# A change to a kernel

A Trainium2 kernel in raw Bass. Each change is traced through the code before it is run; then its result is given, and at the end why.

## The inputs

From the reference program:

~~~python
kernel_name = 'mk_cond_seq_d2_seqx_r4_29cc88'
~~~

The reference program's inputs, by name, type and shape:

~~~text
x: float32 [2, 1024, 288]
cond_1152: float32 [2, 288]
L0_cond_P: float32 [288, 64]
L0_cond_W: float32 [2016, 288]
L0_cond_b: float32 [2016]
L1_cond_qkv_w: float32 [288, 864]
L1_cond_qkv_b: float32 [864]
L1_cond_proj_w: float32 [288, 288]
L1_cond_proj_b: float32 [288]
L1_cond_fc1_w: float32 [288, 1152]
L1_cond_fc1_b: float32 [1152]
L1_cond_fc2_w: float32 [1152, 288]
L1_cond_fc2_b: float32 [288]
L1_cond_ada_w: float32 [288, 1728]
L1_cond_ada_b: float32 [1728]
~~~

## The kernel

This version passes the check below. Parts that the changes do not touch are left out, as marked.

~~~python
from contextlib import ExitStack
import concourse.bass as bass
from concourse import mybir
F32 = mybir.dt.float32
F16 = mybir.dt.float16
ALU = mybir.AluOpType
ACT = mybir.ActivationFunctionType
AX = mybir.AxisListType
B, T, D = 2, 1024, 288
R = 64
H, DH = 16, 18
MLP = 4 * D
P = 128
NT = B * T // P
# ... lines 15 to 25 left out
def build(nc, x, c, pmat, wskew, bskew, qkv_w, qkv_b, proj_w, proj_b, fc1_w, fc1_b, fc2_w, fc2_b, ada_w, ada_b, out):
    with ExitStack() as ctx:
        def sb(name, shape, dt=F32):
            return ctx.enter_context(nc.sbuf_tensor(name, shape, dt))
        def sem(name):
            return ctx.enter_context(nc.semaphore(name))
        psum = ctx.enter_context(nc.psum_tensor("psum", [P, 8, 512], F32))
        bank = [psum[:, i, :] for i in range(8)]
        X = sb("X", [P, NT, D])
# ... lines 35 to 63 left out
        ident = sb("ident", [P, P])
# ... lines 65 to 67 left out
        scratch = sb("scratch", [P, 9320])
        used = [0]
        def part(rows, *dims):
            n = 1
            for d in dims:
                n *= d
            a = scratch[0:rows, used[0]:used[0] + n]
            used[0] += n
            if len(dims) == 2:
                a = a.rearrange("p (a b) -> p a b", a=dims[0])
            if len(dims) == 3:
                a = a.rearrange("p (a b c) -> p a b c", a=dims[0], b=dims[1])
            return a
        VR = part(WROWS, 2, B, WTILES)
        BR = part(WROWS, WTILES)
        ADAB = part(1, 6 * D)
        below = part(P, R + 2)
# ... lines 85 to 91 stand in the diff
        CT = part(P, 3, B)
        SC = part(P, 3, 3, B)
        GA = part(P, 2 * R + 2)
        RI = part(P, R + 2)
# ... lines 96 to 102 stand in the diff
        UP = part(R, B, R)
        NEGI = part(P, R)
        XX = part(P, 2 * R)
        YY = part(P, 2, 2 * R)
        T1 = part(P, R)
        NTs = part(P, R)
        SHT = part(P, 3, 4)
        SH = part(P, 3 * D)
        o = 4 * 2112
        assert used[0] <= o
        GATEB = scratch[0:1, o:o + 2 * D].rearrange("p (g n) -> p g n", g=2)
        SC32 = scratch[:, o + 2 * D:o + 2 * D + 96].rearrange("p (b n) -> p b n", b=3)
        ST = sb("ST", [P, 2, 8, NT])
        MV = sb("MV", [P, 2, NT, 2])
        BN = sb("BN", [P, 2, 6])
        MX = sb("MX", [P, NCH, 64])
# ... lines 119 to 144 left out
        GB2 = scratch[:, 8704:8704 + B * D].rearrange("p (b n) -> p b n", b=B)
        vd = nc.dram_tensor("skew_entries", [B, NSKEW], F32, kind="Internal").ap()
        values_d = nc.dram_tensor("value_rows", [2 * NCH, 8, 2, 16, D], F32, kind="Internal").ap()
        in_p, in_c, in_w, in_br, in_ada, in_adab = (sem(n) for n in ("in_p", "in_c", "in_w", "in_br", "in_ada", "in_adab"))
        in_b2, x_bias = sem("in_b2"), sem("x_bias")
        in_wq, in_wp, in_w1, in_w2 = (sem(n) for n in ("in_wq", "in_wp", "in_w1", "in_w2"))
        in_x = [sem(f"in_x{i}") for i in range(NCH)]
        consts = sem("consts")
        dense = sem("dense")
        pool_step = sem("pool_step")
        ct_clear = sem("ct_clear")
        silu_e = sem("silu_e")
        silu = sem("silu")
        row_psum = sem("row_psum")
        v_sum, v_all, v_out_done, up_clear, up_in = sem("v_sum"), sem("v_all"), sem("v_out_done"), sem("up_clear"), sem("up_in")
        gram = sem("gram")
# ... lines 161 to 167 stand in the diff
        diag, root, basis = sem("diag"), sem("root"), sem("basis")
        rot_psum, rot_sb, z_split = sem("rot_psum"), sem("rot_sb"), sem("z_split")
        delta_ready, x_rot = sem("delta_ready"), sem("x_rot")
        weights = sem("weights")
        folded = sem("folded")
        mod_part = sem("mod_part")
        bn_s, stats, root2, scales = sem("bn_s"), sem("stats"), sem("root2"), sem("scales")
        ht_ones, shift_cols, bias_rows = sem("ht_ones"), sem("shift_cols"), sem("bias_rows")
        xn_ready, tr_ready, t32_ready, cast_done, split_done = (
            sem(n) for n in ("xn_ready", "tr_ready", "t32_ready", "cast_done", "split_done"))
        qk_ready, qk_high, qk_low = sem("qk_ready"), sem("qk_high"), sem("qk_low")
        att_const = sem("att_const")
        col_ready, col_done = sem("col_ready"), sem("col_done")
        tail_ready, tail_act, tail_dve = sem("tail_ready"), sem("tail_act"), sem("tail_dve")
        v_copied = sem("v_copied")
        v_stored = [sem(f"v_stored{i}") for i in range(4)]
        v_in = [sem(f"v_in{i}") for i in range(2 * NCH)]
        mr_psum, mr_ready = sem("mr_psum"), sem("mr_ready")
        max_in = [sem(f"max_in{i}") for i in range(NCH)]
        mx_ready, mx_used = sem("mx_ready"), sem("mx_used")
        s_ready, exp_done = sem("s_ready"), sem("exp_done")
        pv_ready, o_sum, o_norm = (sem(n) for n in ("pv_ready", "o_sum", "o_norm"))
        proj_ready, proj_mul, x_mid = sem("proj_ready"), sem("proj_mul"), sem("x_mid")
        fc1_ready, gelu_sb, g_high, g_low = sem("fc1_ready"), sem("gelu_sb"), sem("g_high"), sem("g_low")
        fc2_ready, y_mul, y_ready = sem("fc2_ready"), sem("y_mul"), sem("y_ready")
        y_out = [sem(f"y_out{i}") for i in range(6)]
        xn_main = sem("xn_main")
        vg_clear, ot_ready, o_turned = sem("vg_clear"), sem("ot_ready"), sem("o_turned")
        PIV = [bank[0], bank[1]]
        SPREAD = [bank[2], bank[5]]
# ... lines 198 to 204 stand in the diff
        work = ["P'", (0, 0), (0, 1), (0, 2), (2, 0), (2, 1), (2, 2), (1, 0), (1, 1), (1, 2), (3, 0), (3, 1), (3, 2),
                "ada 0", "ada 1", "mod", "shift 0", (0, 3), (1, 3), "shift 1", "shift 2"]
        A_STEP = {"P'": 3, "ada 0": 1, "mod": 3, "ada 1": 1, "shift 0": 1, "shift 1": 1, "shift 2": 1}
        ZT_AT = 34
        ADA_ROWS = ((0, 1, 3, 4), (2, 5))
        FG = len(work) - 1
        NFILL = FG + 5
        XDONE = [work.index((i + 2, 2)) + 1 for i in range(2)]
        pieces = []
        for n, w in enumerate(work):
            pieces += [(n, p_) for p_ in range({"P'": 6, "mod": 3}.get(w, 3 if w[0] == "s" else 4 if w[0] == "a" else 6 if w[1] == 3 else 4))]
        last_piece = {n: i for i, (n, _) in enumerate(pieces)}
# ... lines 217 to 222 stand in the diff
            zt, shift = w in ((0, 3), (1, 3)), w[0] == "s"
            each = 1 if zt else A_STEP.get(w, 4)
            if zt:
                k = max(k, ZT_AT)
            if w == "shift 0":
                k += 1
            mine = [k + i // each for i in range(sum(1 for m, _ in pieces if m == n))]
            (thin if zt else silent if shift else short).update(mine)
            piece_at += mine
            k = mine[-1] + 1
        def skew_now(k):
            n = B * (k - 7) if k < 12 else 5 + k - 7
            return range(n, min(n + (2 if k < 12 else 1), B * WTILES)) if k >= 7 else range(0)
        V_END = 33
        NEXP = 3 + SQUARINGS
        LAST = max(piece_at[-1] + 3, EXP_AT + NEXP + 3, R + 1)
# ... lines 239 to 246 left out
        TRB = [bank[0], bank[1]]
        TR3 = [bank[0], bank[1], bank[4]]
        TR0 = [bank[0], bank[1], bank[7]]
        QB = [bank[7], bank[5], bank[6]]
        MXB, OB, PO = [bank[3], bank[4]], [bank[2], bank[7]], [bank[5], bank[6]]
        SB = [[bank[0], bank[1]], MXB]
        FB = [bank[2], bank[3], bank[4]]
        YB = [bank[5], bank[6]]
# ... lines 255 to 257 left out
        UB, CB = [bank[2], bank[5]], [bank[6], bank[7]]
# ... lines 259 to 266 left out
        for pr in range(2 * NCH - 1):
            for k, at in enumerate((6, 6, 7, 8, 9, 9, 10, 11)):
                slots.setdefault(6 * pr + at, []).append(len(jobs))
# ... lines 270 to 294 left out
        def operand(s_, c_, w, g, rows):
            b, u = divmod(s_, 16)
            pr, v = divmod(4 * u + g, 16)
            at = 16 * P * pr + P * v
            return QKT[b][R * c_:R * c_ + rows, w, at:at + P]
# ... lines 300 to 304 left out
        def _(sp):
            for b, (r0, n) in enumerate(BLK):
                sp.dma_start(PS[0:n, b, :], pmat[r0:r0 + n, :]).then_inc(in_p, 16)
# ... lines 308 to 312 left out
            for i in (0, 2, 1, 3):
                b, a = divmod(TPC * i, 8)
                sp.dma_start(X[:, TPC * i:TPC * i + TPC, :], x[b].rearrange("(p a) d -> p a d", a=8)[:, a:a + TPC, :]).then_inc(in_x[i], 16)
# ... lines 316 to 333 left out
            for i in range(0, R - 1, 2):
                at, rows = i * (2 * R - 1 - i) // 2, min(2, R - 1 - i)
                src = bass.AP(tensor=vd.tensor, offset=vd.offset + at, ap=[[R - 2 - i, rows], [NSKEW, B], [1, R - 1 - i]])
# ... lines 337 to 355 left out
            def max_row(n):
# ... lines 357 to 360 left out
                for c_ in range(2):
                    at = 32 * P * (n % 2)
                    row = QKT[n // 2][R * c_ + MROWS:R * c_ + MROWS + 1, 0, at:at + 32 * P]
# ... lines 364 to 374 left out
            for w in range(6, 2 * NCH):
                spread_values(w)
                max_row(w - 4)
            for t in range(NT):
                sp.wait_ge(y_ready, t + 1)
                sp.dma_start(out[t // 8].rearrange("(p a) d -> p a d", a=8)[:, t % 8, :], YT[:, t % 6, :]).then_inc(y_out[t % 6], 16)
            for j in range(6):
                sp.wait_ge(y_out[j], 16 * len(range(j, NT, 6)))
        @block.gpsimd
        def _(pool):
            steps = [0]
            def chain(ins):
                steps[0] += 1
                ins.then_inc(pool_step, 1)
                pool.wait_ge(pool_step, steps[0])
            pool.memset(CT[:, :, :], 0.0).then_inc(ct_clear, 1)
            chain(pool.memset(ident[:, :], 0.0))
            chain(pool.memset(below[:, :], -1.0))
            chain(pool.memset(GA[LOWER, :], 0.0))
            chain(pool.affine_select(out=ident[:, :], in_=ident[:, :], compare_op=ALU.not_equal, fill=1.0, base=0,
                                     pattern=[[-1, P]], channel_multiplier=1))
            for g in range(2):
                half = below[R * g:R * g + R, :]
                chain(pool.affine_select(out=half, in_=half, compare_op=ALU.is_gt, fill=0.0, base=LAG * g,
# ... lines 399 to 405 stand in the diff
                at = slice(R * g, R * g + R)
                chain(pool.tensor_scalar(NEGI[at, :], ident[at, at], -1.0, None, ALU.mult))
            pool.memset(UP[:, :, :], 0.0).then_inc(up_clear, 1)
            for g in range(2):
                for h in range(2):
                    chain(pool.tensor_copy(II[R * g:R * g + R, R * h:R * h + R], ident[R * g:R * g + R, R * g:R * g + R]))
            chain(pool.tensor_copy(order.rearrange("p (v m) -> p v m", v=16), ident.rearrange("p (m v) -> p v m", m=8)))
            chain(pool.tensor_copy(ident16[:, :], ident[:, :]))
            pool.memset(MOD[:, :, :, :], 0.0).then_inc(consts, 1)
            pool.wait_ge(consts, 2)
            chain(pool.memset(lowrow[:, :], 0.0))
            chain(pool.memset(lowrow[64:P, :], -1.0))
            chain(pool.affine_select(out=lowrow[96:P, :], in_=lowrow[96:P, :], compare_op=ALU.not_equal, fill=0.0, base=0,
                                     pattern=[[0, 1]], channel_multiplier=1))
            chain(pool.affine_select(out=lowrow[96:P, :], in_=lowrow[96:P, :], compare_op=ALU.not_equal, fill=0.0, base=-2,
                                     pattern=[[0, 1]], channel_multiplier=1))
# ... lines 422 to 426 left out
            for src, dst, n, s_, r in ((SWQ, WQ, 3 * D, in_wq, slice(0, 96)), (SW1, W1, MLP, in_w1, slice(0, 98))):
# ... lines 428 to 430 left out
                pool.tensor_tensor(dst[:, 2:4, :], src[:, 0:2, :], dst[:, 0:2, :], ALU.subtract).then_inc(weights, 1)
# ... lines 432 to 434 left out
                pool.tensor_tensor(dst[r, 4, :], src[r, 2, :], dst[r, 4, :], ALU.add).then_inc(weights, 1)
# ... lines 436 to 438 left out
            pool.tensor_tensor(W2[:, 1], SW2, W2[:, 0], ALU.subtract).then_inc(weights, 1)
            chain(pool.tensor_copy(TOK, ident[:, 0:8]))
            for j in range(1, 16):
                chain(pool.tensor_tensor(TOK, TOK, ident[:, 8 * j:8 * j + 8], ALU.add))
            for i in range(2):
# ... lines 444 to 446 left out
                pool.tensor_tensor(ZS[:, 1, cols], ZT[:, cols], ZS[:, 0, cols], ALU.subtract).then_inc(z_split, 1)
# ... lines 448 to 451 left out
            chain(pool.tensor_tensor(SWQ[rows, 2, :], SWQ[rows, 2, :], SH[rows, :], ALU.add))
            chain(pool.tensor_copy(WQ[rows, 4, :], SWQ[rows, 2, :]))
            chain(pool.tensor_scalar(WQ[rows, 4, :], WQ[rows, 4, :], lowrow[rows, :], None, ALU.mult))
            pool.tensor_tensor(WQ[rows, 4, :], WQ[rows, 4, :], SWQ[rows, 2, :], ALU.add).then_inc(bias_rows, 1)
            pool.wait_ge(bias_rows, 1)
            for i in range(TPC):
                a_, e = divmod(i, 2)
                hot = TOK.unsqueeze(1).broadcast_to([P, H, 8])
                chain(pool.tensor_scalar(HQ[:, a_, 0, :, e, HALVES:MROWS], hot, MASK[0], None, ALU.mult))
                chain(pool.tensor_scalar(HQ[:, a_, 1, :, e, HALVES:MROWS], hot, -MASK[1], MASK[1], ALU.mult, ALU.add))
# ... lines 462 to 464 left out
            def ones_rows(n):
                b = n // 2 if n < NCH else 0
                pool.tensor_copy(HT[96:P, n % 2, 4, :], batchrow[96:P, b:b + 1].broadcast_to([32, CH])).then_inc(ht_ones, 1)
# ... lines 468 to 477 left out
            for b in range(B):
                r = slice(0, 98)
                chain(pool.tensor_tensor(WPG[:, 0:2, :], SWP[:, 0:2, :], GATE0[:, b, :].unsqueeze(1).broadcast_to([P, 2, D]), ALU.mult))
                chain(pool.tensor_copy(WP[:, b, 0:2, :], WPG[:, 0:2, :]))
                pool.tensor_tensor(WP[:, b, 2:4, :], WPG[:, 0:2, :], WP[:, b, 0:2, :], ALU.subtract).then_inc(folded, 1)
# ... lines 483 to 485 left out
                pool.tensor_tensor(WP[r, b, 4, :], WPG[r, 2, :], WP[r, b, 4, :], ALU.add).then_inc(folded, 1)
# ... lines 487 to 502 left out
            for t in range(NT):
                pool.wait_ge(proj_mul, t + 1)
                pool.tensor_tensor(X[:, t, :], X[:, t, :], YT[:, t % 6, :], ALU.add).then_inc(x_mid, 1)
            for t in range(NT):
                pool.wait_ge(xn_main, TPC * (NCH + t // TPC) + t % TPC + 1)
                pool.wait_ge(g_low, NF * min(t // TPC + 1, TPC - 1) + 2 * (t % TPC) + 1)
                pool.tensor_tensor(X[:, t, :], X[:, t, :], GB2[:, t // 8, :], ALU.add).then_inc(x_bias, 1)
        @block.tensor
        def _(pe):
            def clock(out, left, cols):
                pe.matmul(out[:, 0:cols], left, left[:, 0:1].broadcast_to([P, cols]), start=True, stop=True)
            pe.wait_ge(dense, 1)
            for _ in range(PRELUDE):
                clock(FILL[1], XX[:, :], CH)
            pe.wait_ge(in_p, 48)
            for b, (r0, n) in enumerate(BLK):
# ... lines 519 to 526 stand in the diff
                if p_ == 0 and n >= 2:
                    pe.wait_ge(fill_done, n - 1)
                if work[n] == "P'":
                    h, b = divmod(p_, 3)
                    r0, k = BLK[b]
                    mm = pe.matmul(f[R * h:R * h + R, r0:r0 + k], PS[0:k, b, :], ident[0:k, 0:k], start=True, stop=True)
                elif work[n] == "mod":
                    if p_ == 0:
                        pe.wait_ge(fill_done, work.index("ada 0") + 1)
                    r0, k = BLK[p_]
                    mm = pe.transpose(f[0:k, P * p_:P * p_ + P], AD[:, 0, r0:r0 + k], ident[:, :])
                elif work[n][0] == "s":
                    w, k = int(work[n][-1]), BLK[p_][1]
                    if w + p_ == 0:
                        pe.wait_ge(shift_cols, 2)
                        pe.wait_ge(weights, 2)
# ... lines 543 to 556 left out
                elif work[n][1] < 3:
# ... lines 558 to 561 left out
                    mm = pe.transpose(f[0:k, P * p_:P * p_ + P], X[:, TPC * i + p_, r0:r0 + k], ident[:, :])
                else:
# ... lines 564 to 568 left out
                    for h in range(2):
                        c0 = CH * (i + 2 * h) + 2 * P * q
                        mm = pe.matmul(f[R * h:R * h + R, 2 * P * q:2 * P * (q + 1)], PS[0:k, b, :],
# ... lines 572 to 574 left out
            def gate(n):
                f = MISC
# ... lines 577 to 579 left out
                pe.matmul(f[:, 0:D], ident[0:R, row:row + 1].broadcast_to([R, P]), AD[0:R, 1, :], start=True, stop=True).then_inc(fill_ready, 1)
            def skew_matrix():
                pe.wait_ge(consts, 2)
                pe.wait_ge(up_in, 16 * (R // 2))
                pe.matmul(IIP, ident[:, :], II[:, :], start=True, stop=True)
                for b in range(B):
                    o_ = EXPM[R * b:R * b + R, 0:R]
                    pe.matmul(o_, ident[0:R, 0:R], UP[:, b, :], start=True, stop=False)
                    mm = pe.matmul(o_, UP[:, b, :], NEGI[UPPER, :], start=False, stop=True)
                mm.then_inc(skew_psum, 1)
            def exp_step(n):
                if n == 0:
                    pe.wait_ge(skew_ready, 2)
                pe.wait_ge(exp_sb, n + 1)
                src = YY[:, n % 2, :]
                for h in range(2):
                    cols = slice(R * h, R * h + R)
                    for b in range(B):
                        g = slice(R * b, R * b + R)
                        lhs = (XX if n < 3 else src)[g, R - R * h:2 * R - R * h]
                        mm = pe.matmul(EXPM[g, cols], lhs, src[g, cols], start=True, stop=True)
# ... lines 601 to 623 stand in the diff
                        pass
                    elif k in short or k in thin:
                        clock(out[0:32, :], ident[:, 0:32], SHORT if k in short else THIN)
                    else:
                        clock(out, ident[:, :], KEEP)
                if 0 <= k - EXP_AT - 2 < NEXP:
                    exp_step(k - EXP_AT - 2)
                for i, (n, p_) in enumerate(pieces):
                    if piece_at[i] == k:
                        filler(n, p_)
                if k == ROWS_AT:
                    pe.wait_ge(silu, 1)
                for i in range(2 * (k - ROWS_AT), 2 * (k - ROWS_AT) + 2):
                    if 0 <= i < 6:
                        b, kb = divmod(i, 3)
                        r0, n = BLK[kb]
                        mm = pe.matmul(SPREAD[b][:, r0:r0 + n], SC32[0:n, kb, b:b + 1].broadcast_to([n, P]), ident[0:n, 0:n],
                                       start=True, stop=True)
                        if i == 5:
                            pe.wait_ge(in_br, 16)
                            mm = pe.matmul(BRP, ident[0:WROWS, 0:WROWS], BR, start=True, stop=True)
# ... lines 645 to 648 left out
            def kept(t):
                if t == 1:
                    pe.wait_ge(fill_done, FG + 1)
                pe.matmul(XB[t][:, 0:D], ident[:, :], X[:, t, :], start=True, stop=False)
            for t in (0, 1, 3):
                kept(t)
            pe.wait_ge(basis, 2)
            pe.wait_ge(exp_sb, NEXP + 1)
            last = YY[:, NEXP % 2, :]
            for b in range(B):
                g = slice(R * b, R * b + R)
                mm = pe.matmul(EXPM[g, 0:R], last[g, R:2 * R], V2[g, :], start=True, stop=True)
            mm.then_inc(rot_psum, 1)
            pe.wait_ge(a_sign, R)
            kept(2)
            pe.wait_ge(rot_sb, 1)
            for b in range(B):
                g = slice(R * b, R * b + R)
                mm = pe.matmul(ROTP[g, 0:R], T1[g, :], V2[g, :], start=True, stop=True)
            mm.then_inc(rot_psum, 1)
            clock(PIV[1], ident[:, :], 2 * P)
            pe.wait_ge(rot_sb, 2)
            for b in range(B):
                g = slice(R * b, R * b + R)
                mm = pe.matmul(PIV[0][g, 0:D], NTs[g, :], PT2[g, :], start=True, stop=True)
            mm.then_inc(rot_psum, 1)
            clock(PIV[1], ident[:, :], 2 * P)
# ... lines 676 to 691 left out
            def turn(n, blocks=(0, 1, 2)):
# ... lines 693 to 695 left out
                for b in blocks:
# ... lines 697 to 705 left out
                    for j in range(TPC):
# ... lines 707 to 715 left out
                        if not attended:
                            mm = pe.transpose(f[0:rows, cols], XN[:, n % 2, j, r0:r0 + rows], ident[:, :])
                            continue
                        at = D * (TPC * (n - NCH) + j) + r0
                        if b < 2:
                            mm = pe.transpose(f[:, cols], stage[:, at:at + P], ident[:, :])
                        else:
                            for g in range(3):
                                mm = pe.matmul(f[32 * g:32 * g + 32, cols], stage[:, at:at + 32], ident[:, :], start=True, stop=True)
# ... lines 725 to 740 left out
            def max_turn(out, n):
                pe.wait_ge(mx_used, 8 * (n + 1))
                return pe.transpose(out[0:64, 0:P], MX[:, n, :], ident[:, :])
# ... lines 744 to 789 left out
            for _ in range(3):
                clock(PIV[1], ident[:, :], 2 * P)
            for t in range(TPC, TPC + 2):
                delta(t)
                clock(PIV[1], ident[:, :], 2 * P)
# ... lines 795 to 836 left out
            def turn_values(w):
# ... lines 838 to 841 left out
                for c_ in range(2):
                    pe.wait_ge(ot_ready, 2 * w + c_ + 1)
                    for q in range(4):
                        mm = pe.transpose(OB[c_][:, P * q:P * q + P], OT[c_][:, P * q:P * q + P], ident[:, :])
# ... lines 846 to 922 left out
        def _(act):
            act.wait_ge(in_c, 48)
            act.activation(SC[:, 0], CT[:, :, :], ACT.Exp, scale=-1.0).then_inc(silu_e, 1)
            def fill_out(n):
                act.wait_ge(fill_ready, n + 1)
                f = FILL[n % 2] if n <= FG else MISC
                if n > FG:
# ... lines 930 to 932 left out
                    cp = act.mul(GATE[:, b, :], f[:, 0:D], 1.0 / (FINE * FINE)) if g else act.mul(GATE0[:, b, :], f[:, 0:D], FINE)
                elif work[n] == "P'":
                    cp = act.copy(PT2[:, :], f[:, 0:D])
                elif work[n] == "mod":
                    act.wait_ge(consts, 2)
                    fv = f[:, 0:3 * P].rearrange("p (m v b) -> p v m b", m=3, v=4)[:, :, :, 0:B]
                    for rows, m in ((slice(0, P), slice(0, 2)), (slice(0, 32), slice(2, 3))):
                        for e in range(2):
                            cp = act.activation(SHT[rows, m, e:4:2], fv[rows, 0, m, :], ACT.Copy, scale=FINE)
                        cp.then_inc(shift_cols, 1)
                    for q in range(2):
                        cp = act.activation(MOD[:, q:4:2, 0:2, :], fv[:, q:4:2, 0:2, :], ACT.Copy, scale=FINE, bias=FINE * q)
                        for rep in range(3):
                            cp = act.activation(MOD[32 * rep:32 * rep + 32, q:4:2, 2, :], fv[0:32, q:4:2, 2, :], ACT.Copy, scale=FINE, bias=FINE * q)
                            if rep < 2 or q == 0:
                                cp.then_inc(mod_part, 1)
                elif work[n][0] == "s":
                    w = int(work[n][-1])
                    cp = act.activation(SH[96:P, D * w:D * w + D], f[96:P, 0:D], ACT.Copy, scale=1.0 / FINE)
                elif work[n][0] == "a":
                    g = int(work[n][-1])
                    rows = 32 * len(ADA_ROWS[g])
                    cp = act.copy(AD[0:rows, g, :], f[0:rows, 0:D])
                else:
                    i, b = work[n]
                    if b < 3:
                        k = BLK[b][1]
                        cp = act.copy(XT[0:k, b, CH * i:CH * i + CH], f[0:k, :])
                    else:
                        act.wait_ge(v_all, 1)
                        cp = act.mul(ZT[:, CH * i:CH * i + CH], f[:, :], 1.0 / RANGE)
                cp.then_inc(fill_done, 1)
# ... lines 965 to 971 stand in the diff
                for n, i in last_piece.items():
                    if piece_at[i] == k - 1:
                        fill_out(n)
                if k == EXP_AT:
                    act.wait_ge(skew_psum, 1)
                    for h in range(2):
                        act.mul(XX[:, R * h:R * h + R], EXPM[:, 0:R], (1 - 2 * h) * 2.0 ** -SQUARINGS).then_inc(skew_ready, 1)
            act.wait_ge(diag, 1)
            act.activation(dg[:, 2:3], dg[:, 0:1], ACT.Sqrt, scale=1.0).then_inc(root, 1)
            act.wait_ge(root, 4)
            act.mul(V2[LOWER, :], GA[UPPER, R:2 * R], dg[:, 5:6]).then_inc(basis, 1)
            def norm_root(q):
                l, t0, k = NORMS[q]
                act.wait_ge(stats, q + 1)
                act.activation(ST[:, l, 1, t0:t0 + k], ST[:, l, 0, t0:t0 + k], ACT.Sqrt).then_inc(root2, 1)
            def turn_out(n, l, blocks=(0, 1, 2)):
                if 2 <= n < NCH:
                    act.wait_ge(qk_ready, NQ * (n - 1))
                elif n < NCH + 2 and l is None:
                    act.wait_ge(o_turned, 2 * (UNITS // 4))
                elif NCH < n < 2 * NCH + 2:
                    act.wait_ge(proj_ready, TPC * (n - NCH - 1))
                elif n >= 2 * NCH + 2:
                    act.wait_ge(fc1_ready, NF * (n - 2 * NCH - 1))
                for b in blocks:
                    idx = 3 * n + b
                    act.wait_ge(tr_ready, idx + 1)
                    rows = 96 if b == 2 else P
                    batch = (n % NCH) // 2
                    src, high = (TR3[b] if l is None else TR0[b] if n == 0 else TRB[idx % 2])[0:rows, :], HT[0:rows, n % 2, 4 if b == 2 else b, :]
                    if l is None:
                        act.mul(high, src, FINE).then_inc(cast_done, 1)
                        continue
                    if l == 0:
                        act.activation(high, src, ACT.Copy, scale=MOD[0:rows, 1, b, batch:batch + 1]).then_inc(cast_done, 1)
# ... lines 1007 to 1010 left out
                    for dst, s_ in ((full, t32_ready), (high, cast_done)):
                        act.activation(dst, src, ACT.Identity, scale=MOD[0:rows, 2 * l + 1, b, batch:batch + 1],
                                       bias=MOD[0:rows, 2 * l, b, batch:batch + 1]).then_inc(s_, 1)
            def high(gu):
# ... lines 1015 to 1017 left out
                if w == 2:
# ... lines 1019 to 1021 left out
                    act.mul(SV[:, k % 4, :], UB[gu % 2][:, 0:D], 1.0 / (FINE * FINE)).then_inc(v_copied, 1)
# ... lines 1023 to 1029 left out
                act.mul(dst[:, :, 0:2, :] if w else dst[:, :, 0:3:2, :], src.unsqueeze(2).broadcast_to([P, H, 2, DH]),
                        QSCALE / (FINE * FINE)).then_inc(qk_high, 1)
            def job_out(i):
                act.wait_ge(col_ready, i + 1)
                src = CB[i % 2]
                if jobs[i][0] == "max":
                    act.mul(MRT[:, jobs[i][1], :], src[0:64, 0:P], 1.0 / MROW).then_inc(col_done, 1)
# ... lines 1037 to 1044 left out
            for t in range(TPC):
                act.wait_ge(bn_s, 2 * t + 1)
                act.copy(X[:, t, :], XB[t][:, 0:D]).then_inc(x_rot, 1)
# ... lines 1048 to 1067 left out
            def exponentials(s_):
# ... lines 1069 to 1071 left out
                act.activation(E[:, s_ % 2, :, :], psum[:, 3:5, :] if s_ > PAIRED and s_ % 2 else psum[:, 0:2, :], ACT.Exp, scale=DH ** -0.5 / (QSCALE * QSCALE)).then_inc(exp_done, 1)
# ... lines 1073 to 1079 left out
            for st in range(UNITS + 1):
                if st < UNITS:
                    exponentials(st)
                if st in ROWS_LATER:
                    act.wait_ge(mr_psum, ROWS_LATER[st] - 1)
                    act.mul(MRT[:, ROWS_LATER[st], :], ROWS_BANK[st][0:64, 0:P], 1.0 / MROW).then_inc(mr_ready, 1)
# ... lines 1086 to 1088 left out
            def product_out(t):
# ... lines 1090 to 1092 left out
                act.mul(YT[:, t % 6, :], QB[t % 3][:, 0:D], 1.0 / (FINE * FINE)).then_inc(proj_mul, 1)
            act.activation(primed[:, :], ones[:, 0:1], ACT.Sqrt)
# ... lines 1095 to 1104 left out
            act.activation(primed[:, :], ones[:, 0:1], ACT.Gelu)
            def gelu(n):
                for m in range(NF):
                    if m in TURN1_AT.get(n, ()):
                        turn_out(n + 1, 1, (TURN1_AT[n].index(m),))
                    if n == 2 * NCH + 1 and m == 2:
                        norm_root(NCH + 2)
                    idx = NF * (n - 2 * NCH) + m
                    act.wait_ge(fc1_ready, idx + 1)
                    if idx >= 2:
                        act.wait_ge(g_low, idx - 1)
                    act.activation(G32[:, idx % 2, :], FB[idx % 3], ACT.Gelu, scale=1.0 / (FINE * FINE)).then_inc(gelu_sb, 1)
            for n in range(2 * NCH, 3 * NCH):
                gelu(n)
        @block.vector
        def _(dve):
            dve.memset(XX[:, :], 1.0).then_inc(dense, 1)
            dve.wait_ge(consts, 1)
            dve.wait_ge(in_p, 48)
            dve.tensor_copy(GA[LOWER, LAG:R + LAG], PS[0:R, 0, :]).then_inc(new, 1)
            dve.wait_ge(gram, 1)
            dve.tensor_copy(GA[UPPER, 0:R], EXPM[0:R, 0:R]).then_inc(new, 1)
            def silu_cond():
                dve.wait_ge(silu_e, 1)
                dve.tensor_scalar(SC[:, 1], SC[:, 0], 1.0, None, ALU.add).then_inc(silu_e, 1)
                dve.wait_ge(silu_e, 2)
                dve.reciprocal(SC[:, 2], SC[:, 1]).then_inc(silu_e, 1)
                dve.wait_ge(silu_e, 3)
                dve.tensor_tensor(SC32[:, :, 0:B], SC[:, 2], CT[:, :, :], ALU.mult).then_inc(silu, 1)
            def skew_entries(k):
                for n in skew_now(k):
                    if n == 0:
                        dve.wait_ge(in_w, 16)
                        dve.wait_ge(row_psum, 2)
                    if n >= 4:
                        dve.wait_ge(v_sum, n - 3)
# ... lines 1141 to 1149 stand in the diff
                    dve.wait_ge(skew_ready, 2)
                    op = dve.scalar_tensor_tensor(out=dst, in0=XX[:, :], scalar=0.25, in1=IIP, op0=ALU.mult, op1=ALU.add)
                else:
                    dve.wait_ge(exp_psum, n + 1)
                    if n < 2:
                        op = dve.scalar_tensor_tensor(out=dst, in0=EXPM[:, 0:2 * R], scalar=1.0 / (3 - n), in1=II[:, :], op0=ALU.mult, op1=ALU.add)
                    elif n == 2:
                        op = dve.tensor_copy(dst, EXPM[:, 0:2 * R])
                    else:
# ... lines 1159 to 1167 stand in the diff
                    at = slice(R if k == R else 0, P if k >= LAG else R)
                    if k < R:
                        dve.wait_ge(piv_row, k + 1)
                    if k >= LAG:
# ... lines 1172 to 1185 stand in the diff
                if k == V_END:
                    dve.wait_ge(v_sum, B * WTILES)
                    dve.tensor_tensor(VR[:, 1], VR[:, 0], BRP.unsqueeze(1).broadcast_to([WROWS, B, WTILES]), ALU.add).then_inc(v_all, 1)
                if -1 <= k - EXP_AT - 2 < NEXP:
                    exp_out(k - EXP_AT - 2)
                if k == R - 1:
                    dve.wait_ge(piv_inv, R)
                    dve.tensor_tensor_reduce(DJ, RI[UPPER, 0:R], ident[0:R, 0:R], 0.25, 0.0, ALU.mult, ALU.add, dg[:, 0:1]).then_inc(diag, 1)
# ... lines 1194 to 1205 stand in the diff
            dve.wait_ge(rot_psum, 1)
            dve.tensor_copy(T1[:, :], EXPM[:, 0:R]).then_inc(rot_sb, 1)
            dve.wait_ge(rot_psum, 2)
            dve.tensor_copy(NTs[:, :], ROTP[:, 0:R]).then_inc(rot_sb, 1)
            dve.wait_ge(rot_psum, 3)
            dve.tensor_scalar(ROT[:, 0, :], PIV[0][:, 0:D], RANGE, None, ALU.mult).then_inc(rot_sb, 1)
            dve.wait_ge(rot_sb, 3)
            dve.scalar_tensor_tensor(out=ROT[:, 1, :], in0=PIV[0][:, 0:D], scalar=RANGE, in1=ROT[:, 0, :],
                                     op0=ALU.mult, op1=ALU.subtract).then_inc(rot_sb, 1)
            def stat(l, t):
                idx = NT * l + t
                if t >= 2 or l:
                    dve.wait_ge(bn_s, 2 * idx - 2)
                dve.bn_stats(BN[:, t % 2, :], XB[t][:, 0:D] if t < TPC and l == 0 else X[:, t, :]).then_inc(bn_s, 1)
                dve.wait_ge(bn_s, 2 * idx + 1)
                dve.bn_aggr(MV[:, l, t, :], BN[:, t % 2, :]).then_inc(bn_s, 1)
            def norm_var(q):
                l, t0, k = NORMS[q]
                dve.wait_ge(bn_s, 2 * (NT * l + t0 + k))
                dve.tensor_scalar(ST[:, l, 0, t0:t0 + k], MV[:, l, t0:t0 + k, 1], EPS, None, ALU.add).then_inc(stats, 1)
            def norm_scales(q):
# ... lines 1227 to 1236 left out
                dve.tensor_scalar(s_[:, 5, :], s_[:, 4, :], -0.5, 1.5, ALU.mult, ALU.add).then_inc(scales, 1)
# ... lines 1238 to 1240 left out
            def source(n, l, tiles=range(TPC)):
                if 2 <= n < NCH or n >= 2 * NCH + 2:
                    dve.wait_ge(tr_ready, 3 * n - 3)
                for j in tiles:
                    t = TPC * (n % NCH) + j
                    dve.tensor_scalar(XN[:, n % 2, j, 0:D], X[:, t, :], MV[:, l, t, 0:1], ST[:, l, 6, t:t + 1],
                                      ALU.subtract, ALU.mult).then_inc(xn_main, 1)
# ... lines 1248 to 1250 left out
                dve.tensor_copy(XN[:, n % 2, :, D:DX].rearrange("p t (a c) -> p t a c", a=2),
                                XN[:, n % 2, :, D - 32:D].unsqueeze(2).broadcast_to([P, TPC, 2, 32])).then_inc(xn_ready, 1)
            def split(n, blocks=(0, 1, 2)):
                for b in blocks:
# ... lines 1255 to 1259 left out
                    if NCH <= n < 2 * NCH:
                        dve.scalar_tensor_tensor(out=low, in0=TR3[b][rows, :], scalar=FINE, in1=high,
                                                 op0=ALU.mult, op1=ALU.subtract).then_inc(split_done, 1)
                    elif n < NCH:
                        src = (TR0[b] if n == 0 else TRB[idx % 2])[rows, :]
                        dve.scalar_tensor_tensor(out=low, in0=src, scalar=MOD[rows, 1, b, n // 2:n // 2 + 1], in1=high,
                                                 op0=ALU.mult, op1=ALU.subtract).then_inc(split_done, 1)
                    else:
                        dve.wait_ge(t32_ready, 3 * (n - 2 * NCH) + b + 1)
                        dve.tensor_tensor(low, T32[rows, idx % 2, :], high, ALU.subtract).then_inc(split_done, 1)
            def maximum(s_):
                dve.wait_ge(mx_ready, s_ + 1)
                n, u = divmod(s_, 8)
                dve.tensor_reduce(MX[:, n, :].rearrange("p (c g) -> p c g", c=2)[:, :, 4 * u:4 * u + 4],
                                  psum[:, 3:5, :].rearrange("p a (g c) -> p a g c", g=4), AX.X, ALU.max,
                                  negate=True).then_inc(mx_used, 1)
            def rotated(t, measured=True):
                dve.wait_ge(delta_ready, t + 1)
                dve.tensor_tensor(X[:, t, :], FILL[t % 2][:, 0:D], X[:, t, :], ALU.add).then_inc(x_rot, 1)
# ... lines 1279 to 1301 left out
            def low(gu):
# ... lines 1303 to 1309 left out
                dve.scalar_tensor_tensor(out=rows[:, :, 2 * DH:3 * DH] if w else rows[:, :, DH:2 * DH], in0=src,
                                         scalar=QSCALE / (FINE * FINE), in1=rows[:, :, 0:DH],
                                         op0=ALU.mult, op1=ALU.subtract).then_inc(qk_low, 1)
# ... lines 1313 to 1343 left out
            def normalise(w):
# ... lines 1345 to 1349 left out
                for c_ in range(2):
# ... lines 1351 to 1357 left out
                    dve.tensor_tensor(AO[:, b, :, :, TPC * (n % 2) + 2 * c_ + q, :],
                                      po[:, :, 0:DH].rearrange("p (a e) d -> p a e d", e=2),
                                      RD[:, w % 2, c_, :].rearrange("p (a e) -> p a e", e=2).unsqueeze(3).broadcast_to([P, 8, 2, DH]),
# ... lines 1361 to 1397 left out
            def gelu_split(n):
                c_ = n - 2 * NCH
                for m in range(NF):
# ... lines 1401 to 1411 left out
                    dve.scalar_tensor_tensor(out=GT[c_ % 2][:, 1, m, :], in0=G32[:, idx % 2, :], scalar=FINE,
                                             in1=GT[c_ % 2][:, 0, m, :], op0=ALU.mult, op1=ALU.subtract).then_inc(g_low, 1)
# ... lines 1414 to 1421 left out
            def result(n, j):
# ... lines 1423 to 1429 left out
                dve.tensor_tensor(YT[:, t % 6, :], YT[:, t % 6, :], X[:, t, :], ALU.add).then_inc(y_ready, 1)
# ... lines 1431 to 1453 left out
~~~

## The check

Each version is built for the chip and then run in the instruction-level simulator with its race detector on. The run must end, and the outputs must be finite and agree with the reference within bounds. A version can fail by a data race, a semaphore race, a deadlock, NaN or inf, wrong values, a read of memory that it has not written, or a refusal by the build. The simulator fills memory that was never written with NaN and refuses most reads of bytes that still belong to an earlier tile.

## Change 1, to the kernel above

~~~diff
--- before.py
+++ after.py
@@ -85,7 +85,7 @@
         lowrow = sb("lowrow", [P, 1])
         batchrow = sb("batchrow", [P, B])
         primed = sb("primed", [P, 1])
-        TWO = part(R, R)
+        FOUR = part(R, R)
         II = part(P, P)
         PS = part(P, 3, R)
         PT2 = part(P, D)
@@ -96,7 +96,7 @@
         SG = part(P, R)
         RHO = part(R, R)
         ROWS = part(P, 4, R + 1)
-        CO = part(P, R + 2)
+        CO = part(P, R + 2, 2)
         DJ = part(R, R)
         dg = part(R, 8)
         V2 = part(P, R)
@@ -161,7 +161,7 @@
         state0 = sem("state0")
         piv_row, piv_inv, coef, new = sem("piv_row"), sem("piv_inv"), sem("coef"), sem("new")
         rho_ready, row_ready = sem("rho_ready"), sem("row_ready")
-        a_row, a_sign, two_ready = sem("a_row"), sem("a_sign"), sem("two_ready")
+        a_row, a_sign, masks_ready = sem("a_row"), sem("a_sign"), sem("masks_ready")
         fill_ready, fill_done = sem("fill_ready"), sem("fill_done")
         skew_psum, skew_ready = sem("skew_psum"), sem("skew_ready")
         exp_psum, exp_sb = sem("exp_psum"), sem("exp_sb")
@@ -198,7 +198,7 @@
         FILL = [bank[3], bank[4]]
         EXPM = bank[6]
         MISC = bank[7]
-        TWOP, BELOW, IIP, ROTP = MISC[R:P, 0:R], MISC[:, 2 * R:3 * R + 2], bank[2][:, 0:2 * R], bank[5]
+        FOURP, IIP, ROTP = MISC[R:P, 0:R], bank[2][:, 0:2 * R], bank[5]
         UPPER, LOWER = slice(0, R), slice(R, P)
         XB = [bank[2], bank[3], bank[7], bank[4]]
         BRP = SPREAD[1][0:WROWS, D:D + WTILES]
@@ -217,6 +217,7 @@
         ROWS_AT = 4
         PRELUDE, KEEP, SHORT, THIN = 2, 320, 192, 96
         LAG = 2
+        MASK_AT = 2 * R
         EXP_AT = 44
         piece_at, k, short, thin, silent = [], 7, set(range(ROWS_AT, ROWS_AT + 3)), set(), set()
         for n, w in enumerate(work):
@@ -399,7 +400,7 @@
                                          pattern=[[-1, R + 2]], channel_multiplier=1))
             chain(pool.memset(SC32[:, :, :], 0.0))
             chain(pool.memset(ones[:, :], 1.0))
-            chain(pool.tensor_scalar(TWO, ident[0:R, 0:R], 2.0, None, ALU.mult))
+            chain(pool.tensor_scalar(FOUR, ident[0:R, 0:R], 4.0, None, ALU.mult))
             pool.tensor_copy(GA[UPPER, R:2 * R], ident[0:R, 0:R]).then_inc(consts, 1)
             pool.wait_ge(consts, 1)
             for g in range(2):
@@ -519,8 +520,9 @@
                 mm = pe.matmul(EXPM[0:R, 0:R], PS[0:n, b, :], PS[0:n, b, :], start=(b == 0), stop=(b == 2))
             mm.then_inc(gram, 1)
             pe.wait_ge(consts, 1)
-            pe.matmul(TWOP, ident[0:R, 0:R], TWO, start=True, stop=True)
-            pe.matmul(BELOW, ident[:, :], below[:, :], start=True, stop=True).then_inc(two_ready, 1)
+            for i in range(2):
+                pe.matmul(PIV[i][:, MASK_AT:MASK_AT + R + 2], ident[:, :], below[:, :], start=True, stop=True)
+            pe.matmul(FOURP, ident[0:R, 0:R], FOUR, start=True, stop=True).then_inc(masks_ready, 1)
             clock(FILL[1], XX[:, :], KEEP)
             def filler(n, p_):
                 f = FILL[n % 2]
@@ -601,23 +603,20 @@
                 mm.then_inc(exp_psum, 1)
             for k in range(LAST):
                 j = k - LAG
-                out = PIV[k % 2][LOWER, 0:R + 1]
+                live = R + 1 if j < 2 else R - j
+                out = PIV[k % 2][LOWER, 0:live]
                 if 2 <= k <= R:
                     pe.wait_ge(row_ready, k - 1)
                 if 0 <= j < R - 1:
-                    pe.matmul(out, ident[LOWER, R + j:R + j + 1].broadcast_to([R, R]), ROWS[LOWER, j % 4, :], start=True, stop=False)
+                    pe.wait_ge(a_sign, j + 1)
+                    pe.matmul(out, SG[LOWER, j:j + 1].broadcast_to([R, R]), ROWS[LOWER, j % 4, 0:live], start=True, stop=False)
+                    pe.wait_ge(new, k + 2)
+                    pe.matmul(out, ident[LOWER, R + j:R + j + 1].broadcast_to([R, R]), GA[LOWER, k:k + live],
+                              start=False, stop=True).then_inc(a_row, 1)
                 if k < R:
                     pe.wait_ge(new, k + 2)
                     pe.matmul(PIV[k % 2][UPPER, 0:R + 1], ident[UPPER, k:k + 1].broadcast_to([R, R]), GA[UPPER, k:R + k + 1],
                               start=True, stop=True).then_inc(piv_row, 1)
-                if 0 <= j < R - 1:
-                    if k == LAG:
-                        pe.wait_ge(consts, 2)
-                    pe.wait_ge(new, k + 2)
-                    pe.matmul(out, NEGI[LOWER, j:j + 1].broadcast_to([R, R]), GA[LOWER, k:R + k + 1], start=False, stop=False)
-                    pe.wait_ge(a_sign, j + 1)
-                    pe.matmul(out, SG[LOWER, j:j + 1].broadcast_to([R, R]), GA[LOWER, k:R + k + 1],
-                              start=False, stop=True).then_inc(a_row, 1)
                 if k < R:
                     out = EXPM if k < EXP_AT else SPREAD[1]
                     if k in silent:
@@ -965,7 +964,7 @@
             for k in range(LAST + 1):
                 if k < R - 1:
                     act.wait_ge(piv_inv, k + 1)
-                    act.activation(RHO[:, k:k + 1], RI[UPPER, k:k + 1], ACT.Sqrt, scale=1.0).then_inc(rho_ready, 1)
+                    act.activation(RHO[:, k:k + 1], RI[UPPER, k:k + 1], ACT.Sqrt, scale=FOUR[:, k:k + 1]).then_inc(rho_ready, 1)
                     act.wait_ge(rho_ready, k + 1)
                     act.wait_ge(new, k + 3)
                     act.activation(ROWS[LOWER, k % 4, :], PIV[k % 2][UPPER, 0:R + 1], ACT.Copy, scale=RHO[:, k:k + 1]).then_inc(row_ready, 1)
@@ -1141,9 +1140,6 @@
                     t, b = divmod(n, B)
                     dve.tensor_tensor_reduce(JUNK[:, n % 4, :], WL[:, t, :], SPREAD[b][0:WROWS, 0:D], 1.0, 0.0, ALU.mult, ALU.add,
                                              VR[:, 0, b, t:t + 1]).then_inc(v_sum, 1)
-            def sign(j):
-                dve.scalar_tensor_tensor(out=SG[LOWER, j:j + 1], in0=GA[LOWER, j + LAG:j + LAG + 1], scalar=0.0, in1=TWOP[:, j:j + 1],
-                                         op0=ALU.is_ge, op1=ALU.mult).then_inc(a_sign, 1)
             def exp_out(n):
                 dst = YY[:, (n + 1) % 2, :]
                 if n == -1:
@@ -1159,9 +1155,9 @@
                         dve.wait_ge(exp_sb, n + 1)
                         op = dve.scalar_tensor_tensor(out=dst, in0=YY[:, n % 2, :], scalar=2.0, in1=EXPM[:, 0:2 * R], op0=ALU.mult, op1=ALU.add)
                 op.then_inc(exp_sb, 1)
-            dve.wait_ge(two_ready, 1)
+            dve.wait_ge(masks_ready, 1)
             dve.wait_ge(new, 2)
-            sign(0)
+            dve.tensor_scalar(SG[LOWER, 0:1], GA[LOWER, LAG:LAG + 1], 0.0, 0.5, ALU.is_ge, ALU.subtract).then_inc(a_sign, 1)
             for k in range(LAST):
                 j = k - LAG
                 if k <= R:
@@ -1172,14 +1168,17 @@
                         dve.wait_ge(a_row, j + 1)
                     dve.reciprocal(RI[at, k:k + 1], PIV[k % 2][at, 0:1]).then_inc(piv_inv, 1)
                     dve.wait_ge(piv_inv, k + 1)
-                    dve.scalar_tensor_tensor(out=CO[at, k:k + 1], in0=GA[at, k:k + 1], scalar=RI[at, k:k + 1], in1=BELOW[at, k:k + 1],
-                                             op0=ALU.mult, op1=ALU.mult).then_inc(coef, 1)
+                    mask = MASK_AT + k
+                    dve.scalar_tensor_tensor(out=CO[at, k, :], in0=GA[at, k:k + 1].broadcast_to([at.stop - at.start, 2]), scalar=RI[at, k:k + 1],
+                                             in1=PIV[k % 2][at, 1:mask + 1:mask - 1], op0=ALU.mult, op1=ALU.mult).then_inc(coef, 1)
                     dve.wait_ge(coef, k + 1)
-                    dve.scalar_tensor_tensor(out=GA[at, k + 1:R + k + 1], in0=PIV[k % 2][at, 1:R + 1], scalar=CO[at, k:k + 1],
-                                             in1=GA[at, k + 1:R + k + 1], op0=ALU.mult, op1=ALU.add).then_inc(new, 1)
-                    dve.wait_ge(new, k + 3)
                     if j >= 0:
-                        sign(j + 1)
+                        dve.tensor_scalar(SG[LOWER, j + 1:j + 2], CO[LOWER, k, 0:1], GA[LOWER, k + 1:k + 2], 0.5,
+                                          ALU.is_le, ALU.subtract).then_inc(a_sign, 1)
+                    if k < R:
+                        dve.scalar_tensor_tensor(out=GA[at, k + 1:R + k + 1], in0=PIV[k % 2][at, 1:R + 1], scalar=CO[at, k, 1:2],
+                                                 in1=GA[at, k + 1:R + k + 1], op0=ALU.mult, op1=ALU.add).then_inc(new, 1)
+                        dve.wait_ge(new, k + 3)
                 if k == 2:
                     silu_cond()
                 skew_entries(k)
@@ -1194,12 +1193,12 @@
             dve.wait_ge(root, 1)
             dve.reciprocal(dg[:, 3:4], dg[:, 2:3]).then_inc(root, 1)
             dve.wait_ge(a_sign, R)
-            dve.tensor_reduce(dg[:, 1:2], SG[LOWER, :], AX.X, ALU.add).then_inc(diag, 1)
+            dve.tensor_tensor_reduce(DJ, SG[LOWER, :], FOURP, 0.5, 0.0, ALU.mult, ALU.add, dg[:, 1:2]).then_inc(diag, 1)
             dve.wait_ge(root, 2)
             dve.tensor_scalar(dg[:, 4:5], dg[:, 3:4], dg[:, 0:1], dg[:, 2:3], ALU.mult, ALU.add).then_inc(root, 1)
             dve.wait_ge(root, 3)
             dve.wait_ge(diag, 2)
-            dve.scalar_tensor_tensor(out=dg[:, 5:6], in0=dg[:, 1:2], scalar=1.0, in1=dg[:, 4:5], op0=ALU.subtract, op1=ALU.mult).then_inc(root, 1)
+            dve.tensor_tensor(dg[:, 5:6], dg[:, 1:2], dg[:, 4:5], ALU.mult).then_inc(root, 1)
             dve.wait_ge(root, 4)
             dve.wait_ge(new, R + 2)
             dve.tensor_scalar(V2[UPPER, :], GA[UPPER, R:2 * R], dg[:, 5:6], None, ALU.mult).then_inc(basis, 1)
~~~

### Trace

1. The hunks in order.
 - `TWO` becomes `FOUR`, same [64, 64] shape.
 - `CO` grows from 66 to 132 floats.
 - `two_ready` becomes `masks_ready`.
 - `TWOP` becomes `FOURP` (bank 7, partitions 64-127, columns 0:64), and `BELOW` in bank 7 goes.
 - `MASK_AT = 128` is added.
 - Pool writes 4 times the identity.
 - PE writes `below` into banks 0 and 1 at columns 128:194, then FOURP.
 - The PE loop drops the `NEGI` matmul and the `consts` 2 wait. It multiplies `SG` by `ROWS`, adds GA, and narrows to `live`.
 - The ACT Sqrt takes `scale=FOUR[:, k:k+1]`.
 - `sign` is removed, and `SG[LOWER, 0:1]` comes from a tensor_scalar.
 - CO becomes a pair, the sign is taken before the GA update, and that update runs only for k < 64.
 - The tail uses a tensor_tensor_reduce with FOURP and a plain product.

2. Scratch space. The named parts sum to 4922 floats plus 5*WTILES for VR and BR. The assertion allows 8448, so 66 more floats fit unless WTILES were above 700. Closed.

3. The masks. Banks 0 and 1 later receive `start=True` matmuls at columns 0:65. Does that destroy columns 128:194? The Trainium skill's PSUM page says first_mm clears bits over the bank and quadrants, not data, and unwritten bytes stay readable by VectorE. No mask column is accumulated into later. Loop clocks go to EXPM or SPREAD[1], and fillers to banks 3 and 4. The masks survive.

4. The strided read `PIV[k % 2][at, 1:mask + 1:mask - 1]`. At k=0 it is 1:129:127, columns 1 and 128. At k=30 it is 1:159:157, columns 1 and 158. At k=64 it is 1:193:191, columns 1 and 192. Each has two elements, matching `CO[at, k, :]` and the broadcast to 2. Mask column k is at most 64 of 66. There is one PSUM input; GA and RI start on the same partition. The operands are legal.

5. SG is no longer masked by an identity column, yet the matmul contracts all 64 LOWER rows. Does the sum pick up 64 signs? ROWS is `PIV[UPPER] * RHO[:, k]`, and RHO is Sqrt(FOUR[:, k] * RI). FOUR[:, k] is 4 at row k and 0 elsewhere, so RHO is 2*sqrt(RI) at row k and 0 elsewhere. Only row j of ROWS is nonzero, so the product is ±0.5 * 2 * sqrt(RI) * row = s*r. Adding GA gives s*r + a. The old sum was r - a + 2[a>=0]a = r + s*a. The new row is s times the old one. The update uses PIV[1:] * GA / PIV[0], which does not change with s. LOWER RI has no printed use outside this, since the diagonal uses RI[UPPER]. The values agree.

6. The new sign. At step k the updated entry is GA[k+1] - GA[k]*RI*PIV[1] for rows below the pivot, and that product is `CO[..., 0]`. `is_le` against GA[k+1] is the same as updated value >= 0, then minus 0.5. Only row j+1 of column j+1 matters, and it is below pivot j, where the LAG-shifted mask is -1. Rounding could differ only at values near zero, and the same SG feeds both matmul and tail, so the factorisation stays consistent.

7. `live`. Useful LOWER columns end at 65, so step j needs 66-k = 64-j columns. At j=0 and 1, 65 columns are written. At j=2, 62; at j=62, 2. DVE for k < 64 still reads PIV columns 1:65. Columns beyond live hold values written in the same bank two or more steps earlier, so none are unwritten. They land in GA columns k+live = 66 upward; the live operand `GA[LOWER, k:k + live]` stops at 66. At k=64 only columns 0 and 1 are used. The stale values are finite and are never recycled into live data or V2, which reads GA[UPPER].

8. Semaphore totals. `new` starts at 2 and reaches 66 after k=63. The PE asks for k+2 = 66 at k=64, and the tail asks for R+2 = 66. ACT asks for k+3, at most 65. `a_sign` is 1 plus 63 steps (k=2..64) = 64 = R. `a_row` is 63, as DVE waits. `row_ready` reaches 63, as PE asks at k=64. At k=2 PE wants a_sign 1, new 4 and row_ready 1; the first comes from the sign taken before the loop, the others from steps 0 and 1. At general k, a_sign j+1 and new k+2 come from DVE step k-1, which needs no PE work of step k. No cycle.

9. Bank overlap. The first LOWER matmul at k is issued before `new` k+2. Can DVE still read bank k%2? Its last use was step k-2. row_ready k-1 follows ACT's wait on new k+1, the completion of that step, and ACT's own read. DVE's step k-1 update reads the other bank. ROWS reuse after four steps follows a later a_row chain. Closed.

10. First writes and dropped waits. FOUR is chained before `consts` 1. ACT reaches it through piv_inv, whose DVE producer waited on `consts` 1. The removed consts 2 wait guarded NEGI; `skew_matrix` and the mod evacuation carry their own.

11. GA[LOWER, k+1] is read by the sign instruction, and the next DVE instruction writes it. No wait lies between. This is write-after-read on one queue. The Vector page describes strict FIFO and a pipeline drain, and its stated hazard is read-after-write. CO is waited through `coef` before either reader, and the next step's readers have new k+3. The order holds by the queue.

12. FOURP is now read after a_sign R, while `kept(2)` writes bank 7 after the same count. Does PE overtake the reduce? PE earlier waits for basis 2. Both basis increments follow root 4, which follows diag 2, which the reduce itself increments. So kept(2) is behind it. The call sites of `gate`, also in MISC, are left out, so nothing is concluded from them.

13. Tail values. Reduce gives ±0.5*4*0.5 = ±1, equal to the old 2[a>=0]-1. DJ is rewritten after root 1, which ACT raised after diag 1. Every SG column was written on all LOWER rows.

14. No fault was found. The riskiest new access is the FOURP read against kept(2), closed by `pe.wait_ge(basis, 2)`; next is the unwaited write-after-read on GA. The forecast is a pass.

Verdict before the run: it passes the check (chance of passing: 85 in 100).

### Result

The version failed with a data race.

~~~text
RaceCondition: Single-core race (core 0)
WRITE(scratch) without proper synchronization with prior op READ(scratch) which is DVE instruction #13, but this WRITE is only synchronized with DVE instructions through #12.
Prior Instruction I-5585 : DVE TensorScalarPtr wait:S[coef]>=3 out=[dt.float32@scratch_set+599247:[[9320, 64], [1, 1]]] in=[dt.float32@scratch_set+599638:[[9320, 64], [1, 1]], dt.float32@scratch_set+599053:[[9320, 64], [1, 1]], 0.5] op0=AluOpType.is_le reverse0=False op1=AluOpType.subtract reverse1=False apply_transpose=False is_tensor_scalar_addr=False is_scalar_tensor_tensor=False is_tensor_tensor_scan=False negate_second_output=False  update:S[a_sign]++1
Current Instruction I-5586 : DVE TensorScalarPtr out=[dt.float32@scratch_set+2573:[[9320, 128], [1, 64]]] in=[dt.float32@psum_set+1:[[4096, 128], [1, 64]], dt.float32@scratch_set+3159:[[9320, 128], [1, 1]], dt.float32@scratch_set+2573:[[9320, 128], [1, 64]]] op0=AluOpType.mult reverse0=False op1=AluOpType.add reverse1=False apply_transpose=False is_tensor_scalar_addr=False is_scalar_tensor_tensor=True is_tensor_tensor_scan=False negate_second_output=False  update:S[new]++1
~~~

## Trying a fix

The wait `S[coef]>=3` puts the race at k = 2. Prior instruction I-5585 is the new sign: it reads `GA[LOWER, 3:4]` at 599053, which is 64 * 9320 + 2573. Current instruction I-5586 is the update, whose output starts at 2573 over 128 partitions, so it overwrites that column. The change moved the sign before the update with no wait between them; previously `sign(j + 1)` followed the update and its `new` wait. Step 11 names this order but rules it safe by the queue, which the detector does not accept: the update is synchronized only through DVE instruction #12. The update needs the sign's completion. Initially `a_sign` is 1, and step k raises it to j + 2, so DVE must wait for that value first. The initial sign is already covered at k = 2 through `a_row`.

~~~diff
--- before.py
+++ after.py
@@ -1176,4 +1176,5 @@
                         dve.tensor_scalar(SG[LOWER, j + 1:j + 2], CO[LOWER, k, 0:1], GA[LOWER, k + 1:k + 2], 0.5,
                                           ALU.is_le, ALU.subtract).then_inc(a_sign, 1)
+                        dve.wait_ge(a_sign, j + 2)
                     if k < R:
                         dve.scalar_tensor_tensor(out=GA[at, k + 1:R + k + 1], in0=PIV[k % 2][at, 1:R + 1], scalar=CO[at, k, 1:2],
~~~

The wait holds every lower-half GA update until its sign has read column k + 1. Its count is 2 at k = 2 and 64 at k = 64, always reached by the DVE's preceding instruction, so it adds no cycle and no space. PE's narrower `a_sign` waits are unchanged. The remaining risk is a second fault hidden by this early stop, chiefly a left-out `gate` call writing bank 7 before the FOURP read, or a numerical bound. Chance of passing: 88 in 100.

The patched version passed the check.

The run confirms that the wait on `a_sign` >= j + 2 removes the race, and no second fault showed; the patched version was not run on a chip. It cures the fault: the GA write now follows the sign's completion for k from 2 to 63. At k = 64 no update follows, so there the wait is surplus. The feared `gate` fault rested on left-out lines.

## Why change 1 failed

The race detector's rule is that a DVE write needs a wait or an explicit drain that covers an earlier DVE instruction's read of the same bytes, even on one engine. Before the change no later lower-half update wrote the column that the sign had read.

On the chip, the Trainium skill's Vector page, in what it labels a model, holds an instruction whose output starts in another quadrant than the last SBUF output. SG starts at partition 64 and the update at 0 for k from 2 to 63, so by that model the update already starts after the sign has finished. Likely only the checker objects.

The trace in hindsight. Step 11 went wrong. It found the exact pair, wrote "No wait lies between", and closed with "The order holds by the queue". It took the absence of a stated write-after-read hazard as permission, without asking what the race detector counts as order. It also credited strict FIFO to the Vector page, whose text gives the drain; FIFO stands on other pages.

The printed code pointed the other way: it puts waits between dependent DVE instructions, as in `dve.wait_ge(coef, k + 1)`. In the passing kernel `sign(j + 1)` ran after the update of step k and read column k+1, and the next update wrote from column k+2. The patched version keeps the early sign and adds the wait that step 11 saw missing.

Step 7 has a slip: the slice `GA[LOWER, k:k + live]` stops at 67 for k = 2 and 68 for k = 3, not 66. It is harmless, since Pool clears all of GA[LOWER] first and `live` is still 65 at both steps, so no stale column has landed there yet.

To carry over. When a read is moved ahead of an in-place update on the same compute engine, check whether the update's columns now include the read ones and whether a wait or an explicit drain that covers the reader's completion, directly or through another engine, stands between; under this race detector queue order alone does not count for such a pair.
